# A change to a kernel

A Trainium2 kernel in raw Bass. Each change is traced through the code before it is run; then its result is given, and at the end why.

## The inputs

From the reference program:

~~~python
kernel_name = 'mk_recurrent_d1_jaxref_r2_96d178'
~~~

The reference program's inputs, by name, type and shape:

~~~text
L0_attn_x: float32 [8, 1024, 512]
L0_attn_local_qkv_w: float32 [512, 384]
L0_attn_sparse_qkv_w: float32 [512, 384]
L0_attn_memory_bank: float32 [64, 128]
L0_attn_memory_proj_w: float32 [512, 128]
L0_attn_mem_out_w: float32 [256, 128]
L0_attn_mem_out_b: float32 [128]
L0_attn_pred_in_w: float32 [512, 128]
L0_attn_pred_in_b: float32 [128]
L0_attn_pred1_w: float32 [128, 256]
L0_attn_pred1_b: float32 [256]
L0_attn_pred2_w: float32 [256, 128]
L0_attn_pred2_b: float32 [128]
L0_attn_warboss_w: float32 [512, 512]
L0_attn_warboss_b: float32 [512]
L0_ffn_w1: float32 [512, 2048]
L0_ffn_b1: float32 [2048]
L0_ffn_w2: float32 [2048, 512]
L0_ffn_b2: float32 [512]
~~~

## The kernel

This version passes the check below. Parts that the changes do not touch are left out, as marked.

~~~python
from contextlib import ExitStack
import concourse.bass as bass
from concourse import mybir
F32 = mybir.dt.float32
F32R = mybir.dt.float32r
I32 = mybir.dt.int32
ALU = mybir.AluOpType
ACT = mybir.ActivationFunctionType
AX_X = mybir.AxisListType.X
P = 128
B, S, D = 8, 1024, 512
HD, MEM = 128, 64
WIDTH = 2048
KT = D // P
HALF = 512
TILES = S // P
HTILES = HALF // P
CH = WIDTH // P
# ... lines 19 to 21 left out
SCALE = HD ** -0.5
EPS = 1e-5
# ... lines 24 to 30 stand in the diff
NJ = len(JOBS)
BANKS = 8
U_KS, U_KL, U_VL, U_VS = 0, 2, 4, 6
T_QL, T_QS, T_MEM, T_PRED = range(4)
def wait_alone(eng, sem, value, passed):
    eng.wait_ge(sem, value)
    eng.sem_inc(passed, 1)
# ... lines 38 to 41 left out
def build(nc, x, w, out):
    xnT_d = nc.dram_tensor("xnT_scratch", [2 * B, P, KT, 2, HALF], F32)
    kv_d = nc.dram_tensor("kv_scratch", [B, P, 8, 2, HALF], F32)
    tile_d = nc.dram_tensor("tile_scratch", [B * TILES, P, 2, 4, P], F32)
    ffn_d = nc.dram_tensor("ffn_scratch", [CH, P, 2, 2, D], F32)
    with ExitStack() as outer:
        def sb(name, shape, dt):
            return outer.enter_context(nc.sbuf_tensor(name, shape, dt))
# ... lines 50 to 70 stand in the diff
        def sem(name):
            return ctx.enter_context(nc.semaphore(name))
        wp_hi = sb("wp_hi", [P, KT, 8 * P], F32R)
        wp_lo = sb("wp_lo", [P, KT, 8 * P], F32R)
        sm = sb("sm", [P, 7, P], F32)
        sm_hi = sb("sm_hi", [P, 7, P], F32R)
        sm_lo = sb("sm_lo", [P, 7, P], F32R)
        bkT = sb("bkT", [P, 2, MEM], F32)
        bkT_s = sb("bkT_s", [P, 2, 2, MEM], F32R)
# ... lines 80 to 87 stand in the diff
        b_mo = sb("b_mo", [P, 1], F32)
        xin = sb("xin1", [P, HTILES, D], F32)
# ... lines 90 to 94 left out
        xn = sb("xn", [P, HTILES, D], F32)
# ... lines 96 to 107 left out
        we = sb("we", [P, HTILES, 2, MEM], F32)
# ... lines 109 to 112 left out
        ffn = sb("ffn", [P, 2, 2, D], F32R)
# ... lines 114 to 118 left out
        rows_in = sem("rows_in")
# ... lines 120 to 123 left out
        kv_l = sem("kv1_l")
        tiles_l = sem("tiles_l")
# ... lines 126 to 132 stand in the diff
        bkT_split = sem("bkT_split")
        bm_ps = sem("bm_ps")
# ... lines 135 to 152 left out
        sp_passed, pe_passed = sem("sp1_passed"), sem("pe_passed")
# ... lines 154 to 169 left out
        with nc.Block() as block:
            @block.sync
            def _(sp):
                sp.dma_start(xin[:, :, :], x[0, 0:HALF, :].rearrange("(t p) d -> p t d", p=P)).then_inc(x_in, 16)
# ... lines 174 to 176 left out
                for k in range(KT):
                    pairs = wp[:, k, 2 * P:8 * P].rearrange("p (i h n) -> p i h n", h=2, n=P)
                    for head, weights in enumerate((w["local_qkv_w"], w["sparse_qkv_w"])):
# ... lines 180 to 184 left out
                sp.dma_start(sm[:, 0:2, :], w["mem_out_w"].rearrange("(k p) n -> p k n", p=P)).then_inc(sm_in, 16)
                sp.dma_start(sm[:, 2:4, :], w["pred1_w"].rearrange("p (k n) -> p k n", k=2)).then_inc(sm_in, 16)
                sp.dma_start(sm[:, 4:6, :], w["pred2_w"].rearrange("(k p) n -> p k n", p=P)).then_inc(sm_in, 16)
                sp.dma_start(sm[0:MEM, 6, :], w["memory_bank"]).then_inc(sm_in, 16)
                sp.dma_start(b_pi[:, :], column("pred_in_b")).then_inc(sm_in, 16)
                sp.dma_start(b_p2[:, :], column("pred2_b")).then_inc(sm_in, 16)
                sp.dma_start(b_mo[:, :], column("mem_out_b")).then_inc(sm_in, 16)
# ... lines 192 to 200 stand in the diff
                sp.dma_start(xin[:, :, :], x[0, HALF:S, :].rearrange("(t p) d -> p t d", p=P)).then_inc(x_in, 16)
                def load_ffn(chunk):
                    raw = ffn[:, :, LOW, :].bitcast(F32)
                    sp.dma_start(raw[:, W1, :].rearrange("p (k n) -> p k n", n=P),
                                 w["w1"].rearrange("(k p) n -> p k n", p=P)[:, :, bass.ds(chunk * P, P)])\
                        .then_inc(ffn_in, 16)
                    sp.dma_start(raw[:, W2, :], w["w2"].rearrange("(c p) n -> p c n", p=P)
                                 [:, bass.ds(chunk, 1), :].rearrange("p c n -> p (c n)")).then_inc(ffn_in, 16)
                load_ffn(0)
                def steps(b):
                    for hh in range(2):
                        n = 2 * b + hh
                        nb = (b + 1) & (B - 1)
                        wait_alone(sp, xn_ready, n + 2, sp_passed)
                        sp.dma_start(xin[:, :, :],
                                     x[bass.ds(nb, 1), hh * HALF:(hh + 1) * HALF, :]
# ... lines 217 to 225 left out
                        wait_alone(sp, kv_l, 4 * n + 2, sp_passed)
                        store_kv(0)
                        wait_alone(sp, ffn_l, n + 1, sp_passed)
                        sp.dma_start(ffn_d[bass.ds(n, 1), :, :, :, :].rearrange("a p i s n -> p (a i s n)"),
                                     ffn[:, :, :, :].bitcast(F32).rearrange("p i s n -> p (i s n)")).then_inc(ffn_st, 16)
                        wait_alone(sp, tiles_l, 4 * n + 4, sp_passed)
                        sp.dma_start(tile_d[bass.ds(n * HTILES, HTILES), :, :, :, :]
# ... lines 233 to 235 left out
                        wait_alone(sp, ffn_st, 16 * n + 16, sp_passed)
                        load_ffn((n + 1) & (CH - 1))
                        wait_alone(sp, kv_l, 4 * n + 4, sp_passed)
                        store_kv(2)
                steps(0)
                with sp.Fori(1, B) as b:
                    steps(b)
                sp.wait_ge(xnT_st, 16 * 2 * B)
                sp.wait_ge(kv_st, 16 * 4 * B)
                sp.wait_ge(tiles_st, 16 * 2 * B)
                sp.wait_ge(ffn_st, 16 * 2 * B)
# ... lines 247 to 266 stand in the diff
                                    (ww_lo[:, k - KT, :], ww[:, k - KT, :], ww_hi[:, k - KT, :]))
                    pool.tensor_tensor(lo_, src, hi.bitcast(F32), ALU.subtract).then_inc(w_split, 1)
                def left(value, hi, ready):
                    pool.tensor_tensor(value, value.bitcast(F32), hi.bitcast(F32), ALU.subtract).then_inc(ready, 1)
                def steps(b):
                    for hh in range(2):
                        n = 2 * b + hh
                        for name, slot in (("ql", T_QL), ("qs", T_QS), ("kl", "kl"), ("ks", "ks"), ("p2", T_PRED),
# ... lines 275 to 278 left out
                            elif name in ("v01", "v23"):
                                c = slice(2 * P * slot, 2 * P * (slot + 1))
# ... lines 281 to 290 left out
            def _(act):
# ... lines 292 to 309 left out
                for k in range(KT):
                    nc.scalar.activation(ww_hi[:, k, :], ww[:, k, :], ACT.Copy).then_inc(w_h, 1)
# ... lines 312 to 383 left out
            def _(dve):
                def subtract(out, value, hi):
                    return nc.vector.tensor_tensor(out, value, hi.bitcast(F32), ALU.subtract)
                def layer_norm(n):
# ... lines 388 to 405 left out
                    for _ in range(NEWTON):
                        link(nc.vector.tensor_tensor(nt[:, :], rstd[:, :], rstd[:, :], ALU.mult))
                        link(nc.vector.tensor_tensor(nt[:, :], nt[:, :], var[:, :], ALU.mult))
                        link(nc.vector.scalar_tensor_tensor(out=rstd[:, :], in0=nt[:, :], scalar=1.5, in1=rstd[:, :],
                                                            op0=ALU.add, op1=ALU.mult))
                    for t in range(HTILES):
                        last = nc.vector.tensor_scalar(xn[:, t, :], xin[:, t, :], mv[:, t, 0:1],
                                                       rstd[:, t:t + 1], ALU.subtract, ALU.mult)
# ... lines 414 to 416 left out
                dve.wait_ge(consts, CONSTS)
                nc.vector.tensor_copy(sm_hi[:, :, :], sm[:, :, :]).then_inc(sm_split, 1)
                dve.wait_ge(sm_split, 1)
                subtract(sm_lo[:, :, :], sm[:, :, :], sm_hi[:, :, :]).then_inc(sm_split, 1)
                for k in range(KT):
                    dve.wait_ge(bank_read, k + 1)
                    subtract(xnT[:, 0, k, LOW, :], xnT32[:, k, :], xnT[:, 0, k, HI, :])\
                        .then_inc(xlo_ready, 1)
                dve.wait_ge(bkT_out, 1)
# ... lines 426 to 439 stand in the diff
                        n = 2 * b + hh
                        for name, slot in (("mp", XP), ("pi", PIN)):
                            dve.wait_ge(bank_read, done(n, name))
                            subtract(act_lo[:, slot, :], act32[:, slot, :], act_hi[:, slot, :]).then_inc(lo_ready, 1)
                        dve.wait_ge(job_done, done(n, "ms"))
                        part = ps[:, bank(hh, "ms"), :].rearrange("p (t i m) -> p t i m", i=2, m=MEM)
                        nc.vector.tensor_copy(mscore[:, :, :], part[:, :, 1, :]).then_inc(ms_step, 1)
                        dve.wait_ge(ms_step, 2 * n + 1)
                        nc.vector.tensor_tensor(mscore[:, :, :], mscore[:, :, :], part[:, :, 0, :], ALU.add)\
# ... lines 449 to 464 left out
                        subtract(act_hi[MEM:P, WT, :], act32[MEM:P, WT % 2, :], act_hi[MEM:P, WT, :]).then_inc(lo_ready, 1)
                        dve.wait_ge(ghi_ready, n + 1)
                        subtract(gelu_lo[:, :, :], gelu[:, :, :], gelu_hi[:, :, :]).then_inc(lo_ready, 1)
                        for k in range(KT):
                            dve.wait_ge(bank_read, done(n, f"tr{k}"))
                            subtract(xnT[:, 1 - hh, k, LOW, :], xnT32[:, k, :], xnT[:, 1 - hh, k, HI, :]).then_inc(xlo_ready, 1)
# ... lines 471 to 475 left out
            def _(pe):
# ... lines 477 to 481 left out
                pe.wait_ge(consts, CONSTS)
# ... lines 483 to 486 left out
                nc.tensor.transpose(ps[:, BANKS - 1, 0:MEM], sm[0:MEM, 6, :], ident[0:MEM, 0:MEM]).then_inc(bkT_ps, 1)
# ... lines 488 to 493 left out
                def steps(b):
                    for hh in range(2):
                        n = 2 * b + hh
                        for name in JOBS:
# ... lines 498 to 539 left out
                            elif name == "mo":
# ... lines 541 to 546 left out
                                last = nc.tensor.matmul(dst, bm_lo[0:MEM, :], act_hi[0:MEM, WT, :], start=False,
                                                        stop=True)
                            elif name in ("v01", "v23"):
                                v = slice(VL * P, (VS + 1) * P)
                                for tt in range(2):
                                    t = 2 * int(name == "v23") + tt
                                    c = slice(t * P, (t + 1) * P)
# ... lines 554 to 560 left out
                                last = transposes(int(name[2]), bk)
                            last.then_inc(job_done, 1)
# ... lines 563 to 569 stand in the diff
    with ExitStack() as ctx:
        def sb(name, shape, dt):
            return ctx.enter_context(nc.sbuf_tensor(name, shape, dt))
        def sem(name):
            return ctx.enter_context(nc.semaphore(name))
# ... lines 575 to 577 left out
        w1 = sb("w1s", [P, W1_RING, 2, D], F32R)
        w2 = sb("w2s", [P, W2_RING, 2, D], F32R)
# ... lines 580 to 596 left out
        pT_s = sb("pT_s", [P, TILES, 2, 2, P], F32R)
        at = sb("at", [P, 2 * P], F32)
        at_hi = sb("at_hi", [P, 2, 2 * P], F32R)
# ... lines 600 to 606 stand in the diff
        acc = ctx.enter_context(nc.psum_tensor("acc", [P, HTILES, D], F32))
        w1_in = [sem(f"w1_in{j}") for j in range(W1_RING)]
# ... lines 609 to 615 stand in the diff
        pT_h, pT_l = sem("pT_h"), sem("pT_l")
        at_h, at_l = sem("at_h"), sem("at_l")
        f1_done = sem("f1_done")
        f2_done = sem("f2_done")
        ffn_done = sem("ffn_done")
# ... lines 621 to 626 left out
        tanh_ready = sem("tanh_ready")
# ... lines 628 to 633 left out
        nml_ready = sem("nml_ready")
        masked = sem("masked")
# ... lines 636 to 647 stand in the diff
        with nc.Block() as block:
            @block.sync
            def _(sp):
                def load_w1(C, c):
                    if not known_first(C, W1_RING):
                        wait_alone(sp, f1_done, C - W1_RING + 1, sp_passed)
                    sp.dma_start(w1[:, c % W1_RING, :, :].bitcast(F32).rearrange("p s n -> p (s n)"),
                                 ffn_d[c % CH, :, W1, :, :].rearrange("p s n -> p (s n)"))\
                        .then_inc(w1_in[c % W1_RING], 16)
                def load_w2(C, c):
                    if not known_first(C, W2_RING):
                        wait_alone(sp, f2_done, C - W2_RING + 1, sp_passed)
                    sp.dma_start(w2[:, c % W2_RING, :, :].bitcast(F32).rearrange("p s n -> p (s n)"),
                                 ffn_d[c % CH, :, W2, :, :].rearrange("p s n -> p (s n)"))\
                        .then_inc(w2_in[c % W2_RING], 16)
                def load_kv(unit, src):
                    sp.dma_start(kv[:, unit:unit + 2, :, :].bitcast(F32).rearrange("p u s n -> p (u s n)"),
                                 kv_d[bass.ds(src, 1), :, unit:unit + 2, :, :]
                                 .rearrange("a p u s n -> p (a u s n)")).then_inc(kv_in[unit], 16)
                def load_xn(h, parity, src):
                    if not known_first(h, 2):
                        wait_alone(sp, f1_done, CH * (h - 1), sp_passed)
                    for k in range(KT):
                        sp.dma_start(xnT[:, parity, k, :, :].bitcast(F32).rearrange("p s n -> p (s n)"),
                                     xnT_d[bass.ds(src, 1), :, k, :, :].rearrange("a p s n -> p (a s n)"))\
                            .then_inc(xnT_in[parity][k], 16)
                def load_tl(m, T, src):
                    if not known_first(m, TL_RING):
                        wait_alone(sp, mix_done, m - TL_RING + 1, sp_passed)
                    sp.dma_start(tl[:, T % TL_RING, :, :, :].bitcast(F32).rearrange("p i s n -> p (i s n)"),
                                 tile_d[bass.ds(src, 1), :, :, :, :].rearrange("a p i s n -> p (a i s n)"))\
                        .then_inc(tl_in[T % TL_RING], 16)
                load_tl(0, 0, 0)
                load_kv(U_KS, 0)
                load_w1(0, 0)
                load_xn(0, 0, 0)
                load_w1(1, 1)
                load_kv(U_KL, 0)
# ... lines 686 to 698 stand in the diff
                                 gate[:, T % HTILES, :]).then_inc(out_st[T % HTILES], 16)
                def slots(b):
                    nb = (b + 1) & (B - 1)
                    for T in range(TILES):
                        m, C = b * TILES + T, b * BC + T * HC
                        c = T * HC
# ... lines 705 to 712 stand in the diff
                            load_kv(U_KS, nb)
                        if T == 0 and not known_first(b, 1):
                            wait_alone(sp, pv_done, m - 1, sp_passed)
                            load_kv(U_VL, b)
# ... lines 717 to 723 left out
                        if T == TILES - 1:
                            wait_alone(sp, sl_done, m + 1, sp_passed)
                            load_kv(U_KL, nb)
# ... lines 727 to 730 left out
                        if T == 0 and not known_first(b, 1):
                            wait_alone(sp, pv_done, m, sp_passed)
                            load_kv(U_VS, b)
                        load_w2(C + 5, c + 5)
                        if T % 2 == 0:
# ... lines 736 to 749 stand in the diff
            def _(act):
                def sparse_scores(m, parity):
                    act.wait_ge(ss_done, m + 1)
                    if not known_first(m, 2):
                        act.wait_ge(masked, m - 1)
                    nc.scalar.activation(sc[:, parity, :], scores[:, :], ACT.Copy, scale=SCALE).then_inc(sc_ready, 1)
                def chunk(C, c):
                    act.wait_ge(f1_done, C + 1)
                    if not known_first(C, 2):
                        act.wait_ge(h_l, C - 1)
                        act.wait_ge(f2_done, C - 1)
                    bias = b1[:, c % CH:c % CH + 1]
                    nc.scalar.activation(h32[:, c % 2, :], hid[:, :], ACT.Relu, bias=bias)
                    nc.scalar.activation(h_hi[:, c % 2, :], hid[:, :], ACT.Relu, bias=bias).then_inc(h_h, 1)
                def transposed(g, t):
                    i = 2 * g + t
                    act.wait_ge(tr_done, i + 1)
                    for j in range(2):
                        if not known_first(i, 1):
                            act.wait_ge(pT_l, 2 * i - 1 + j)
                        c = slice(j * 512, (j + 1) * 512)
# ... lines 771 to 774 left out
                def head_out(g, head):
                    act.wait_ge(pv_done, g + 1)
                    if not known_first(g, 1):
# ... lines 778 to 789 stand in the diff
                def sparse_exponents(m, T):
                    act.wait_ge(nms_ready, m + 1)
                    nc.scalar.activation(prob[:, 1 + T % 2, :], sc[:, T % 2, :], ACT.Exp,
                                         bias=nms[:, T % 2:T % 2 + 1]).then_inc(es_ready, 1)
                def local_probabilities(m):
                    act.wait_ge(nml_ready, m + 1)
                    nc.scalar.activation(prob[:, 0, :], scores[:, :], ACT.Exp, bias=nml[:, :], scale=SCALE,
                                         accum_out=sums[:, 0:1]).then_inc(el_ready, 1)
                    act.wait_ge(invl_ready, m + 1)
                    nc.scalar.activation(prob[:, 0, :], prob[:, 0, :], ACT.Copy, scale=inv[:, 0:1])\
                        .then_inc(pl_ready, 1)
                def slots(b):
                    for T in range(TILES):
                        m, C, c = b * TILES + T, b * BC + T * HC, T * HC
                        h = 2 * b + T // HTILES
                        some = not known_first(m, 1)
                        sparse_scores(m, T % 2)
                        chunk(C, c)
# ... lines 808 to 820 stand in the diff
                                head_out(m - 1, 1)
# ... lines 822 to 827 stand in the diff
                        if T % 2 == 1:
                            head_out(m - 1, 0)
                slots(0)
                with act.Fori(1, B) as b:
                    slots(b)
                last = B * TILES - 1
# ... lines 834 to 841 stand in the diff
                    return nc.gpsimd.tensor_tensor(out_, value, hi_.bitcast(F32), ALU.subtract).then_inc(ready, 1)
# ... lines 843 to 845 left out
                def transposed(g, t):
                    i = 2 * g + t
                    for j in range(2):
                        pool.wait_ge(pT_h, 2 * i + j + 1)
                        half = slice(j * HTILES, (j + 1) * HTILES)
# ... lines 851 to 855 left out
                def residual(m, T):
                    t = T % HTILES
                    pool.wait_ge(gate_ready, m + 1)
                    pool.wait_ge(mix_ready, m + 1)
# ... lines 860 to 867 stand in the diff
                        m, C, c = b * TILES + T, b * BC + T * HC, T * HC
                        some = not known_first(m, 1)
                        chunk(C, c)
                        if some:
                            transposed(m - 1, 0)
                        chunk(C + 1, c + 1)
                        if T % 2 == 0:
                            if some:
                                transposed(m - 1, 1)
                            chunk(C + 2, c + 2)
                            if some:
                                head_out(m - 1, 1)
                            if not known_first(m, HTILES):
                                residual(m - HTILES, T)
                        else:
                            if not known_first(m, HTILES):
# ... lines 884 to 890 left out
                with pool.Fori(1, B) as b:
                    slots(b)
                last = B * TILES - 1
                transposed(last, 0)
                transposed(last, 1)
                residual(last - 3, TILES - 4)
                head_out(last, 1)
                for T in range(HTILES + 1, TILES):
                    residual((B - 1) * TILES + T, T)
            @block.vector
            def _(dve):
                def apply_threshold(m, T):
                    dve.wait_ge(step, 1 + STEPS * (T + 1))
                    dve.wait_ge(es_ready, m + 1)
                    nc.vector.scalar_tensor_tensor(out=prob[:, 1 + T % 2, :], in0=sc[:, T % 2, :], scalar=kth[:, :],
                                                   in1=prob[:, 1 + T % 2, :], op0=ALU.is_ge, op1=ALU.mult,
# ... lines 907 to 918 stand in the diff
                        dve.wait_ge(prod_ready, m - 1)
                    nc.vector.scalar_tensor_tensor(out=mixed[:, t % 2, :], in0=o[:, :], scalar=0.5, in1=half_bias[:, :],
                                                   op0=ALU.mult, op1=ALU.add).then_inc(mix_ready, 1)
                def full_max(m):
# ... lines 923 to 925 left out
                    nc.vector.tensor_scalar(nml[:, :], mxl[:, :], -SCALE, None, ALU.mult).then_inc(nml_ready, 1)
                def full_inverse(m):
                    dve.wait_ge(el_ready, m + 1)
# ... lines 929 to 935 stand in the diff
                        return done[0]
# ... lines 937 to 940 left out
                    for r in range(ROUNDS):
                        own = slice(8 * r, 8 * r + 8)
                        dve.wait_ge(step, l_step)
                        l_step = count(nc.vector.max(top_l[:, own], larger[:, :]))
                        if r < ROUNDS_S:
# ... lines 946 to 955 stand in the diff
                            full_inverse(m)
# ... lines 957 to 963 left out
                        if r == 0:
                            nc.vector.tensor_scalar(nms[:, T % 2:T % 2 + 1], top_l[:, 0:1], -1.0, None, ALU.mult)\
# ... lines 966 to 969 left out
                                                           ALU.min))
# ... lines 971 to 979 stand in the diff
                        if not known_first(m, 1):
                            apply_threshold(m - 1, (T - 1) % TILES)
                        if T == 0:
                            if not known_first(m, 1):
# ... lines 984 to 987 left out
                slots(0)
# ... lines 989 to 995 stand in the diff
            def _(pe):
                def f1(C, c, h):
                    pe.wait_ge(w1_in[c % W1_RING], (16 // W1_RING) * (C - c % W1_RING) + 16)
                    if not known_first(C, 1):
                        pe.wait_ge(h_h, C)
                    r, parity = c % W1_RING, (c // CH) % 2
                    for k in range(KT):
                        if c % CH == 0:
                            pe.wait_ge(xnT_in[parity][k], 8 * (h - parity) + 16)
                        n = slice(k * P, (k + 1) * P)
                        last = product(nc, hid[:, :], w1[:, r, HI, n], w1[:, r, LOW, n],
                                       xnT[:, parity, k, HI, :], xnT[:, parity, k, LOW, :], k == 0, k == KT - 1)
                    last.then_inc(f1_done, 1)
                def f2(C, c, h):
                    pe.wait_ge(h_l, C + 1)
                    r = c % W2_RING
                    pe.wait_ge(w2_in[r], (16 // W2_RING) * (C - r) + 16)
# ... lines 1013 to 1027 stand in the diff
                                       tl[:, r, LOW, slot, :], kv[:, unit + j, HI, :], kv[:, unit + j, LOW, :],
                                       True, True)
                    last.then_inc(done, 1)
                def transposes(own):
                    for j in range(TILES):
                        last = nc.tensor.transpose(scores[:, j * P:(j + 1) * P], prob[:, own, j * P:(j + 1) * P],
                                                   ident[:, :])
                    last.then_inc(tr_done, 1)
                def head_out(g, unit):
                    for j in range(TILES):
                        if j % HTILES == 0:
                            pe.wait_ge(pT_l, 4 * g + 3 + j // HTILES)
                        u, c = unit + j // HTILES, slice((j % HTILES) * P, (j % HTILES + 1) * P)
                        last = product(nc, o[:, 0:2 * P], kv[:, u, HI, c], kv[:, u, LOW, c], pT_s[:, j, HI, :, :],
                                       pT_s[:, j, LOW, :, :], j == 0, j == TILES - 1)
                    last.then_inc(pv_done, 1)
                def mix(m, r):
                    n = slice((r % 2) * P, (r % 2 + 1) * P)
                    for j in range(2):
                        product(nc, o[:, :], at_hi[:, j, n], at_lo[:, j, n], ww_hi[:, j, :], ww_lo[:, j, :],
                                j == 0, False)
                    for j in (T_MEM, T_PRED):
                        last = product(nc, o[:, :], tl[:, r, HI, j, :], tl[:, r, LOW, j, :], ww_hi[:, j, :],
                                       ww_lo[:, j, :], False, j == T_PRED)
                    last.then_inc(mix_done, 1)
# ... lines 1053 to 1057 left out
                def slots(b):
                    for T in range(TILES):
                        m, C, c = b * TILES + T, b * BC + T * HC, T * HC
                        h, t = 2 * b + T // HTILES, T % HTILES
                        some = not known_first(m, 1)
# ... lines 1063 to 1079 left out
                        f1(C + 1, c + 1, h)
                        if T % 2 == 0:
                            if some:
# ... lines 1083 to 1086 left out
                            f1(C + 2, c + 2, h)
                            if some:
# ... lines 1089 to 1092 left out
                            if some:
                                if not known_first(m, 3):
                                    pe.wait_ge(mix_ready, m - 2)
                                if T == 2:
# ... lines 1097 to 1106 stand in the diff
                            f2(C, c, h)
                            if not known_first(m, 2):
                                pe.wait_ge(mix_ready, m - 2)
                                mix(m - 2, (T - 2) % TL_RING)
                            f1(C + 2, c + 2, h)
# ... lines 1112 to 1114 left out
                            f1(C + 3, c + 3, h)
                            if not known_first(m, 2):
                                pe.wait_ge(mix_ready, m - 1)
                            if T == 1:
                                pe.wait_ge(kv_in[U_VL], 16 * b + 16)
                            head_out(g, U_VL)
                        f2(C + 2, c + 2, h)
                slots(0)
                with pe.Fori(1, B) as b:
# ... lines 1124 to 1163 left out
~~~

## The check

Each version is built for the chip and then run in the instruction-level simulator with its race detector on. The run must end, and the outputs must be finite and agree with the reference within bounds. A version can fail by a data race, a semaphore race, a deadlock, NaN or inf, wrong values, a read of memory that it has not written, or a refusal by the build. The simulator fills memory that was never written with NaN and refuses most reads of bytes that still belong to an earlier tile.

## Change 1, to the kernel above

~~~diff
--- before.py
+++ after.py
@@ -24,7 +24,6 @@
 LOWEST, HIGHEST = -3.0e38, 3.0e38
 RSQRT_SEED = float(0x5F3759DF)
 NEWTON = 3
-LO_ROW = 32
 MP, PI, QL, QS, KL, KS, VL, VS = range(8)
 JOBS = ["mp", "pi", "ql", "ms", "p1a", "p1b", "qs", "wt", "kl", "ks", "p2",
         "tr0", "tr1", "tr2", "tr3", "mo", "v01", "v23"]
@@ -50,21 +49,20 @@
         ident = sb("ident", [P, P], F32)
         ww_hi = sb("ww_hi", [P, KT, D], F32R)
         ww_lo = sb("ww_lo", [P, KT, D], F32R)
-        rows = sb("rows", [P, D], F32R)
-        pick = sb("pick", [P, P], F32R)
+        b2 = sb("b2", [P, D], F32)
         half_bias = sb("half_bias", [P, D], F32)
         b1 = sb("b1", [P, CH], F32)
-        stage1(nc, x, w, xnT_d, kv_d, tile_d, ffn_d, ident, ww_hi, ww_lo, rows, pick, half_bias, b1)
-        stage2(nc, x, xnT_d, kv_d, tile_d, ffn_d, ident, ww_hi, ww_lo, rows, pick, half_bias, b1, out)
+        stage1(nc, x, w, xnT_d, kv_d, tile_d, ffn_d, ident, ww_hi, ww_lo, b2, half_bias, b1)
+        stage2(nc, x, xnT_d, kv_d, tile_d, ffn_d, ident, ww_hi, ww_lo, b2, half_bias, b1, out)
 HI, LOW = 0, 1
 W1, W2 = 0, 1
-def stage1(nc, x, w, xnT_d, kv_d, tile_d, ffn_d, ident, ww_hi, ww_lo, rows, pick, half_bias, b1):
+def stage1(nc, x, w, xnT_d, kv_d, tile_d, ffn_d, ident, ww_hi, ww_lo, b2, half_bias, b1):
     XP, PIN, WT = range(3)
     LO = ["xp", "pin", "wt", "gelu"]
     KV_SLOT = {"ks": 0, "kl": 1}
     PER = 2 * NJ
     SM_LOADS = 9
-    CONSTS = 7
+    CONSTS = 3
     with ExitStack() as ctx:
         def sb(name, shape, dt):
             return ctx.enter_context(nc.sbuf_tensor(name, shape, dt))
@@ -80,8 +78,6 @@
         bm = sb("bm", [P, P], F32)
         bm_hi = sb("bm_hi", [P, P], F32R)
         bm_lo = sb("bm_lo", [P, P], F32R)
-        pick32 = sb("pick32", [P, P], F32)
-        rows32 = sb("rows32", [P, D], F32)
         b_pi = sb("b_pi", [P, 1], F32)
         b_p1 = sb("b_p1", [P, 2], F32)
         b_p2 = sb("b_p2", [P, 1], F32)
@@ -126,7 +122,6 @@
         consts = sem("consts")
         w_h = sem("w_h")
         w_split = sem("w_split")
-        rows_h = sem("rows_h")
         sm_split = sem("sm_split")
         bkT_ps = sem("bkT_ps")
         bkT_out = sem("bkT_out")
@@ -192,9 +187,7 @@
                 with nc.allow_non_contiguous_dma(reason="biases by column"):
                     sp.dma_start(b_p1[:, :], w["pred1_b"].rearrange("(k p) -> p k", p=P)).then_inc(sm_in, 16)
                     sp.dma_start(b1[:, :], w["b1"].rearrange("(k p) -> p k", p=P)).then_inc(sm_in, 16)
-                sp.wait_ge(consts, 1)
-                for row in (0, LO_ROW):
-                    sp.dma_start(rows32[row:row + 1, :], w["b2"].rearrange("(a n) -> a n", a=1)).then_inc(rows_in, 16)
+                sp.dma_start(b2[:, :], w["b2"].partition_broadcast(P)).then_inc(rows_in, 16)
                 sp.dma_start(half_bias[:, :], w["warboss_b"].partition_broadcast(P)).then_inc(rows_in, 16)
                 sp.dma_start(ww[:, :, :], w["warboss_w"].rearrange("(k p) n -> p k n", p=P)).then_inc(ww_in, 16)
                 sp.wait_ge(xn_ready, 1)
@@ -247,20 +240,12 @@
                 sp.wait_ge(ffn_in, 32 * (2 * B + 1))
             @block.gpsimd
             def _(pool):
-                pool.memset(rows32[:, :], 0.0).then_inc(consts, 1)
+                pool.memset(sm[MEM:P, 6, :], 0.0).then_inc(consts, 1)
                 pool.wait_ge(consts, 1)
-                pool.memset(sm[MEM:P, 6, :], 0.0).then_inc(consts, 1)
+                pool.memset(ident[:, :], 0.0).then_inc(consts, 1)
                 pool.wait_ge(consts, 2)
-                pool.memset(ident[:, :], 0.0).then_inc(consts, 1)
-                pool.wait_ge(consts, 3)
-                pool.memset(pick32[:, :], 0.0).then_inc(consts, 1)
-                pool.wait_ge(consts, 4)
                 pool.affine_select(out=ident[:, :], in_=ident[:, :], compare_op=ALU.not_equal, fill=1.0,
                                    base=0, pattern=[[-1, P]], channel_multiplier=1).then_inc(consts, 1)
-                for i, row in enumerate((0, LO_ROW)):
-                    pool.wait_ge(consts, 5 + i)
-                    pool.affine_select(out=pick32[:, :], in_=pick32[:, :], compare_op=ALU.not_equal, fill=1.0,
-                                       base=-row, pattern=[[0, P]], channel_multiplier=1).then_inc(consts, 1)
                 for k in range(2 * KT):
                     pool.wait_ge(w_h, k + 1)
                     lo_, src, hi = ((wp_lo[:, k, :], wp[:, k, :], wp_hi[:, k, :]) if k < KT else
@@ -426,14 +411,8 @@
                 subtract(bkT_s[:, 1, :, :], bkT[:, :, :], bkT_s[:, 0, :, :]).then_inc(bkT_split, 1)
                 dve.wait_ge(bm_out, 1)
                 subtract(bm_lo[:, :], bm[:, :], bm_hi[:, :]).then_inc(bm_split, 1)
-                dve.wait_ge(rows_in, 16 * 3)
-                dve.wait_ge(consts, CONSTS)
-                nc.vector.tensor_copy(pick[:, :], pick32[:, :])
+                dve.wait_ge(rows_in, 16 * 2)
                 nc.vector.tensor_scalar(half_bias[:, :], half_bias[:, :], 0.5, None, ALU.mult)
-                nc.vector.tensor_copy(rows[:, :], rows32[:, :]).then_inc(rows_h, 1)
-                dve.wait_ge(rows_h, 1)
-                lo_rows = slice(LO_ROW, 2 * LO_ROW)
-                subtract(rows[lo_rows, :], rows32[lo_rows, :], rows[lo_rows, :])
                 layer_norm(1)
                 def steps(b):
                     for hh in range(2):
@@ -563,7 +542,7 @@
                 steps(0)
                 with pe.Fori(1, B) as b:
                     steps(b)
-def stage2(nc, x, xnT_d, kv_d, tile_d, ffn_d, ident, ww_hi, ww_lo, rows, pick, half_bias, b1, out):
+def stage2(nc, x, xnT_d, kv_d, tile_d, ffn_d, ident, ww_hi, ww_lo, b2, half_bias, b1, out):
     HC = CH // HTILES
     BC = 2 * CH
     W1_RING, W2_RING, TL_RING = 2, 4, 4
@@ -600,7 +579,8 @@
         at_lo = sb("at_lo", [P, 2, 2 * P], F32R)
         mixed = sb("mixed", [P, 2, D], F32)
         gate = sb("gate", [P, HTILES, D], F32)
-        xin = sb("xin", [P, D], F32)
+        xin = sb("xin", [P, 2, D], F32)
+        th = sb("th", [P, D], F32)
         scores = ctx.enter_context(nc.psum_tensor("scores", [P, S], F32))
         hid = ctx.enter_context(nc.psum_tensor("hid", [P, HALF], F32))
         o = ctx.enter_context(nc.psum_tensor("o", [P, D], F32))
@@ -609,7 +589,7 @@
         w2_in = [sem(f"w2_in{j}") for j in range(W2_RING)]
         kv_in = {U_KS: sem("ks_in"), U_KL: sem("kl_in"), U_VL: sem("vl_in"), U_VS: sem("vs_in")}
         xnT_in = [[sem(f"xnT_in{j}{k}") for k in range(KT)] for j in range(2)]
-        xr_in = sem("xr_in")
+        xr_in = [sem(f"xr_in{j}") for j in range(2)]
         tl_in = [sem(f"tl_in{j}") for j in range(TL_RING)]
         out_st = [sem(f"out_st{t}") for t in range(HTILES)]
         h_h, h_l = sem("h_h"), sem("h_l")
@@ -636,12 +616,14 @@
         invs_ready = sem("invs_ready")
         invl_ready = sem("invl_ready")
         gate_ready = sem("gate_ready")
+        sum_ready = sem("sum_ready")
         mix_ready = sem("mix_ready")
         prod_ready = sem("prod_ready")
         fin_ready = sem("fin_ready")
         sp_passed, dve_passed = sem("sp_passed"), sem("dve_passed")
-        R_GATES = 2
-        R_MAX, R_INVERSE, R_MIX = (5, 3), (6, 4), (11, 7)
+        R_SUMS, R_GATE = 2, 4
+        R_MAX, R_INVERSE = (5, 3), (6, 4)
+        R_MIX_EVEN, R_MIX_ODD = 1, 7
         STEPS = 2 + (2 * ROUNDS - 1) + (2 * ROUNDS_S - 1) + 2
         def known_first(v, least):
             return isinstance(v, int) and v < least
@@ -686,13 +668,11 @@
                 for c in range(W2_RING - 1):
                     load_w2(c, c)
                 load_tl(1, 1, 1)
-                load_kv(U_VL, 0)
-                load_kv(U_VS, 0)
                 def load_x(m, b, T):
-                    if not known_first(m, 1):
-                        wait_alone(sp, fin_ready, m, sp_passed)
-                    sp.dma_start(xin[:, :], x[bass.ds(b, 1), T * P:(T + 1) * P, :]
-                                 .rearrange("a p n -> p (a n)")).then_inc(xr_in, 16)
+                    if not known_first(m, 2):
+                        wait_alone(sp, fin_ready, m - 1, sp_passed)
+                    sp.dma_start(xin[:, T % 2, :], x[bass.ds(b, 1), T * P:(T + 1) * P, :]
+                                 .rearrange("a p n -> p (a n)")).then_inc(xr_in[T % 2], 16)
                 def store(m, b, T):
                     wait_alone(sp, fin_ready, m + 1, sp_passed)
                     sp.dma_start(out[bass.ds(b, 1), T * P:(T + 1) * P, :].rearrange("a p n -> p (a n)"),
@@ -705,8 +685,8 @@
                         def finished():
                             if not known_first(m, HTILES):
                                 store(m - 4, b if T >= 4 else b - 1, (T - 4) % TILES)
-                            if not known_first(m, HTILES - 1):
-                                load_x(m - 3, b if T >= 3 else b - 1, (T - 3) % TILES)
+                            if not known_first(m, 2):
+                                load_x(m - 2, b if T >= 2 else b - 1, (T - 2) % TILES)
                             load_tl(m + 2, T + 2, m + 2 if T < TILES - 2 else nb * TILES + T + 2 - TILES)
                         if T == TILES - 1:
                             wait_alone(sp, ss_done, m + 1, sp_passed)
@@ -736,14 +716,17 @@
                             finished()
                         load_w1(C + 5, c + 5)
                         load_w2(C + 6, c + 6)
+                        if T == 0 and known_first(b, 1):
+                            load_kv(U_VL, 0)
+                            load_kv(U_VS, 0)
                 slots(0)
                 with sp.Fori(1, B) as b:
                     slots(b)
                 for T in range(HTILES, TILES):
                     m = (B - 1) * TILES + T
                     store(m, B - 1, T)
-                    if T < TILES - 1:
-                        load_x(m + 1, B - 1, T + 1)
+                    if T < TILES - 2:
+                        load_x(m + 2, B - 1, T + 2)
                 for t in range(HTILES):
                     sp.wait_ge(out_st[t], 16 * 2 * B)
             @block.scalar
@@ -778,12 +761,12 @@
                         act.wait_ge(at_l, g)
                     nc.scalar.activation(at[:, :], o[:, 0:2 * P], ACT.Copy)
                     nc.scalar.activation(at_hi[:, head, :], o[:, 0:2 * P], ACT.Copy).then_inc(at_h, 1)
-                def gates(h):
-                    for t in range(HTILES):
-                        act.wait_ge(ffn_done, HTILES * h + t + 1)
-                        if not known_first(h, 1):
-                            act.wait_ge(out_st[t], 16 * h)
-                        nc.scalar.activation(gate[:, t, :], acc[:, t, :], ACT.Tanh, scale=0.5).then_inc(tanh_ready, 1)
+                def gates(m, t):
+                    act.wait_ge(sum_ready, m + 1)
+                    if not known_first(m, 1):
+                        act.wait_ge(gate_ready, m)
+                    nc.scalar.activation(th[:, :], gate[:, t, :], ACT.Tanh,
+                                         scale=0.5).then_inc(tanh_ready, 1)
                 def sparse_probabilities(m, own):
                     act.wait_ge(invs_ready, m + 1)
                     nc.scalar.activation(prob[:, own, :], prob[:, own, :], ACT.Copy, scale=inv[:, 1:2]).then_inc(ps_ready, 1)
@@ -808,13 +791,13 @@
                         if some:
                             sparse_probabilities(m - 1, 1 + (T - 1) % 2)
                             transposed(m - 1, 0)
-                        if T % HTILES == 0 and some:
-                            gates(h - 1)
                         chunk(C + 1, c + 1)
                         if T % 2 == 0:
                             if some:
                                 transposed(m - 1, 1)
                             sparse_exponents(m, T)
+                            if not known_first(m, HTILES):
+                                gates(m - HTILES, T % HTILES)
                             chunk(C + 2, c + 2)
                             local_probabilities(m)
                             if some:
@@ -822,6 +805,8 @@
                         else:
                             sparse_exponents(m, T)
                             local_probabilities(m)
+                            if not known_first(m, HTILES):
+                                gates(m - HTILES, T % HTILES)
                             chunk(C + 2, c + 2)
                             transposed(m - 1, 1)
                         chunk(C + 3, c + 3)
@@ -834,8 +819,11 @@
                 sparse_probabilities(last, 1 + last % 2)
                 transposed(last, 0)
                 transposed(last, 1)
-                gates(2 * B - 1)
+                for t in range(2):
+                    gates(last - HTILES + 1 + t, t)
                 head_out(last, 1)
+                for t in range(2, HTILES):
+                    gates(last - HTILES + 1 + t, t)
             @block.gpsimd
             def _(pool):
                 def lo(out_, value, hi_, ready):
@@ -860,8 +848,8 @@
                     nc.gpsimd.tensor_tensor(gate[:, t, :], gate[:, t, :], mixed[:, t % 2, :], ALU.mult)\
                         .then_inc(prod_ready, 1)
                     pool.wait_ge(prod_ready, m + 1)
-                    pool.wait_ge(xr_in, 16 * m + 16)
-                    nc.gpsimd.tensor_tensor(gate[:, t, :], gate[:, t, :], xin[:, :], ALU.add)\
+                    pool.wait_ge(xr_in[T % 2], 8 * (m - T % 2) + 16)
+                    nc.gpsimd.tensor_tensor(gate[:, t, :], gate[:, t, :], xin[:, T % 2, :], ALU.add)\
                         .then_inc(fin_ready, 1)
                 def slots(b):
                     for T in range(TILES):
@@ -907,12 +895,19 @@
                                                    accum_out=sums[:, 1:2]).then_inc(masked, 1)
                     dve.wait_ge(masked, m + 1)
                     nc.vector.reciprocal(inv[:, 1:2], sums[:, 1:2]).then_inc(invs_ready, 1)
-                def gates(h):
+                def sums_of_half(h):
                     for t in range(HTILES):
-                        dve.wait_ge(tanh_ready, HTILES * h + t + 1)
-                        nc.vector.scalar_tensor_tensor(out=gate[:, t, :], in0=gate[:, t, :], scalar=1.0,
-                                                       in1=acc[:, t, :], op0=ALU.add, op1=ALU.mult)\
-                            .then_inc(gate_ready, 1)
+                        if t < HTILES - 1:
+                            dve.wait_ge(ffn_done, (HTILES - 1) * h + t + 1)
+                        else:
+                            dve.wait_ge(f2_done, CH * (h + 1))
+                        if not known_first(h, 1):
+                            dve.wait_ge(out_st[t], 16 * h)
+                        nc.vector.tensor_tensor(gate[:, t, :], acc[:, t, :], b2[:, :], ALU.add).then_inc(sum_ready, 1)
+                def gates(m, t):
+                    dve.wait_ge(tanh_ready, m + 1)
+                    nc.vector.scalar_tensor_tensor(out=gate[:, t, :], in0=th[:, :], scalar=1.0, in1=gate[:, t, :],
+                                                   op0=ALU.add, op1=ALU.mult).then_inc(gate_ready, 1)
                 def mix(m, t):
                     dve.wait_ge(mix_done, m + 1)
                     if not known_first(m, 2):
@@ -929,7 +924,7 @@
                     nc.vector.reciprocal(inv[:, 0:1], sums[:, 0:1]).then_inc(invl_ready, 1)
                 def search(m, T, b):
                     done = [1 + STEPS * T]
-                    r_max, r_inverse, r_mix = R_MAX[T % 2], R_INVERSE[T % 2], R_MIX[T % 2]
+                    r_max, r_inverse = R_MAX[T % 2], R_INVERSE[T % 2]
                     def count(ins):
                         ins.then_inc(step, 1)
                         done[0] += 1
@@ -946,10 +941,15 @@
                             own_s = slice(1 + 8 * r, 9 + 8 * r)
                             dve.wait_ge(step, s_step)
                             s_step = count(nc.vector.max(top_s[:, own_s], smaller[:, :]))
-                        if r == r_mix and not known_first(m, 2):
-                            mix(m - 2, (T - 2) % HTILES)
-                        if r == R_GATES:
-                            gates_of_half(m, T, b)
+                        if T % 2 == 1 and not known_first(m, 2):
+                            if r == R_MIX_EVEN:
+                                mix(m - 3, (T - 3) % HTILES)
+                            if r == R_MIX_ODD:
+                                mix(m - 2, (T - 2) % HTILES)
+                        if r == R_SUMS and T % HTILES == 0 and not known_first(m, 1):
+                            sums_of_half(2 * b + T // HTILES - 1)
+                        if r == R_GATE and not known_first(m, HTILES):
+                            gates(m - HTILES, T % HTILES)
                         if r == r_max:
                             full_max(m)
                         if r == r_inverse:
@@ -971,9 +971,6 @@
                     dve.wait_ge(step, merged)
                     count(nc.vector.tensor_reduce(kth[:, :], ranked[:, :], AX_X, ALU.max))
                     assert done[0] == 1 + STEPS * (T + 1)
-                def gates_of_half(m, T, b):
-                    if T % HTILES == 0 and not known_first(m, 1):
-                        gates(2 * b + T // HTILES - 1)
                 def slots(b):
                     for T in range(TILES):
                         m = b * TILES + T
@@ -989,7 +986,9 @@
                 with dve.Fori(1, B) as b:
                     slots(b)
                 apply_threshold(B * TILES - 1, TILES - 1)
-                gates(2 * B - 1)
+                sums_of_half(2 * B - 1)
+                for t in range(HTILES):
+                    gates((B - 1) * TILES + HTILES + t, t)
                 mix(B * TILES - 2, HTILES - 2)
                 mix(B * TILES - 1, HTILES - 1)
             @block.tensor
@@ -1013,15 +1012,14 @@
                     start = c % CH == 0
                     for t in range(HTILES):
                         if start and not known_first(C, 1):
-                            pe.wait_ge(gate_ready, HTILES * (h - 1) + t + 1)
+                            pe.wait_ge(sum_ready, HTILES * (h - 1) + t + 1)
                         last = product(nc, acc[:, t, :], h_hi[:, c % 2, t * P:(t + 1) * P],
                                        h_lo[:, c % 2, t * P:(t + 1) * P], w2[:, r, HI, :], w2[:, r, LOW, :],
-                                       start, False)
+                                       start, c % CH == CH - 1)
                         if t == HTILES - 1:
                             last.then_inc(f2_done, 1)
-                        if c % CH == CH - 1:
-                            nc.tensor.matmul(acc[:, t, :], pick[:, :], rows[:, :], start=False, stop=True)\
-                                .then_inc(ffn_done, 1)
+                        elif c % CH == CH - 1:
+                            last.then_inc(ffn_done, 1)
                 def head_scores(r, slot, unit, done):
                     for j in range(2):
                         last = product(nc, scores[:, j * 512:(j + 1) * 512], tl[:, r, HI, slot, :],
@@ -1097,10 +1095,10 @@
                                     pe.wait_ge(kv_in[U_VS], 16 * b + 16)
                                 head_out(g, U_VS)
                             f2(C + 1, c + 1, h)
+                            f1(C + 3, c + 3, h)
                             if some:
                                 pe.wait_ge(at_l, g + 1)
                                 mix(m - 2, (T - 2) % TL_RING)
-                            f1(C + 3, c + 3, h)
                         else:
                             pe.wait_ge(pT_h, 4 * g + 2)
                             head_scores(T % TL_RING, T_QL, U_KL, sl_done)
~~~

### Trace

1. The hunks, in diff order.
 - `LO_ROW`, `rows`, `pick` go; `b2 [P, D]` F32 arrives in the outer stack. `CONSTS` goes from 7 to 3.
 - Stage 1 loses `pick32`, `rows32`, `rows_h`. SP loads `b2` with a broadcast on `rows_in`. The Pool memset chain is shortened. DVE waits `rows_in` 32 instead of 48 and drops its copies.
 - Stage 2: `xin` becomes `[P, 2, D]`, `th [P, D]` is new, `xr_in` becomes two semaphores, `sum_ready` is new. The round constants become `R_SUMS, R_GATE = 2, 4` and `R_MIX_EVEN, R_MIX_ODD = 1, 7`.
 - SP: the first `U_VL`/`U_VS` loads move to the end of slot 0; `load_x` runs two tiles ahead.
 - ACT: `gates(m, t)` runs once per slot, from `gate` into `th`.
 - Pool: `residual` reads `xin[:, T % 2, :]`.
 - DVE: `sums_of_half`, a per-tile `gates`, and mixes in odd slots only.
 - PE: `f2` drops the bias matmul, waits `sum_ready`, and moves `ffn_done`; `mix` follows `f1(C + 3)` in even slots.

2. Constants. Do the Pool increments still match the waits? The memset of `sm[MEM:P, 6, :]` gives 1, the memset of `ident` gives 2, the `affine_select` gives 3. The Pool waits are 1 and 2, and PE and DVE wait for `CONSTS` = 3. The select waits for 2, so the memset it reads has completed. The counts agree.

3. `b2`. Who writes it before the first read? `sp.dma_start(b2[:, :], w["b2"].partition_broadcast(P)).then_inc(rows_in, 16)` and the `half_bias` load bring `rows_in` to 32. DVE waits `16 * 2`, the full total of both loads, so both have landed. The only stage 2 reader is `sums_of_half`, also on DVE, later in its order. The removed `consts` wait of this hunk guarded only `pick32`; an earlier DVE wait on `consts` remains.

4. Operands and space. `tensor_tensor(gate, acc, b2, ALU.add)` has one PSUM tensor input, the most VectorE may take. The other new reads are of SBUF. ScalarE writes `th` in SBUF. Net growth in stage 2 is 4 KiB less 512 bytes per partition; the total cannot be formed, since many allocations are left out.

5. `xin` counts. In stage 2, `load_x(m - 2)` starts at m = 2 with tile 0. `residual(0)` waits `xr_in[0]` for 16, `residual(2)` for 8·2 + 16 = 32, `residual(1)` on `xr_in[1]` for 16, and `residual(63)` for 8·62 + 16 = 512, that is 32 loads. Slot reuse: `load_x(2)` waits `fin_ready` 1, the end of `residual(0)`. Each semaphore has one load in flight, and no early completion can fill another's count.

6. `f2` and the sums. With CH = 16, `f2(15)` increments `ffn_done` for t = 0, 1, 2 and `f2_done` for t = 3. `sums_of_half(0)` waits `ffn_done` 1, 2, 3 and `f2_done` 16. Those increments come from the last product of each bank, on completion. `f2(16)` waits `sum_ready` 1 to 4 before its `start` matmuls overwrite the banks. That closes the accumulator reuse; `acc` is read by nothing after the sum.

7. DVE mixes. m = 1 skips through `known_first(m, 2)`. m = 3 does `mix(0)` at round 1 and `mix(1)` at round 7; m = 5 does 2 and 3; m = 63 does 60 and 61; the tail does 62 and 63. Does PE starve? At m = 5 PE's first `mix_ready` wait is m - 2 = 3, met by `mix(2)` at round 1 of that slot, whose PE mix came in slot 4. PE's later wait is 4, met by `mix(3)` at round 7. That works provided DVE reaches round 7.

8. The per-tile gate at m = 4, an even slot. ACT order: `sparse_exponents`, `gates(0, 0)`, `chunk(C + 2, ...)`, `local_probabilities`. DVE order: sums at round 2, gates at round 4, maximum at 5, inverse at 6. ACT waits `sum_ready` 1, met at round 2, and issues the tanh; DVE at round 4 waits `tanh_ready` 1. Nothing ahead of ACT's gate needs a DVE step after round 4. Slot 4 proceeds.

9. The per-tile gate at m = 5, an odd slot. `R_MAX, R_INVERSE = (5, 3), (6, 4)`, so `r_max` = 3 and `r_inverse` = 4, while `R_GATE` is 4 too. The loop body prints `if r == R_GATE and not known_first(m, HTILES): gates(m - HTILES, T % HTILES)` ahead of `if r == r_inverse: full_inverse(m)`. So in round 4 DVE issues `gates(1, 1)` first, with `dve.wait_ge(tanh_ready, m + 1)`, that is 2.

10. Can ACT bring `tanh_ready` to 2 beforehand? ACT's odd branch is `sparse_exponents(m, T)`, `local_probabilities(m)`, then `gates(m - HTILES, T % HTILES)`. Up to slot 4 it has issued one tanh, so the count is 1. Inside `local_probabilities(5)` stands `act.wait_ge(invl_ready, m + 1)`, that is 6. The printed increment of `invl_ready` is the reciprocal in `full_inverse`, once per tile; tiles 0 to 4 give 5. The sixth is `full_inverse(5)`, which DVE issues only after `gates(1, 1)`.

11. Does another path break the circle? DVE round 3 runs `full_max(5)` and gives `nml_ready`, so ACT gets through its exponent and raises `el_ready` to 6, then stops at `invl_ready` 6. DVE stands at `tanh_ready` 2. A wait stands in its engine's instruction stream; ScalarE and VectorE queues are strict FIFO in the Trainium skill on PSUM, so neither engine can take the later instruction first. The tanh increments come only from ACT's `gates`. The cycle is closed: ACT needs DVE's inverse, DVE needs ACT's tanh.

12. Is it schedule dependent? No: b = 0 is unrolled with integer m, and `known_first(5, 4)` is false, so both gate calls are emitted. Every run that reaches slot 5 stops there.

13. Remaining places. `th` is guarded by ACT's wait on `gate_ready` m for the previous reader. `gate[:, t, :]` reuse is guarded by `out_st[t]` at 16·h. The `U_VL` and `U_VS` loads end slot 0, where SP needs `f1_done` 4 and `f2_done` 3; the printed PE slot 0 issues `f1(3)` and `f2(2)`, and head 0's value read comes in slot 1 behind `kv_in[U_VL]`. In the tail, ACT's gates are issued with no DVE inverse pending, so that part would finish.

14. Weighing: the buffer guards checked close, and no printed line gives an earlier race or a refusal. The circle between `tanh_ready` and `invl_ready` in tile 5 is certain on every schedule. The forecast is that DVE and ACT stop there and the run never ends.

Verdict before the run: it deadlocks (chance of passing: 3 in 100).

### Result

The version deadlocked.

~~~text
DeadlockException: Deadlock detected!
simulate(): machine quiescent with 34 timeline(s) still parked — deadlock:
  core 0 I-2385: parked on SemWait { wait: SyncWait { sync_type: semaphore, id: 201, ant_name: Some("fin_ready"), wait_mode: sem_ge_imm, wait_value: Some(2), wait_reg: None }, receive_overhead_ns: 0 }
  core 0 I-3275: parked on SemWait { wait: SyncWait { sync_type: semaphore, id: 196, ant_name: Some("invl_ready"), wait_mode: sem_ge_imm, wait_value: Some(6), wait_reg: None }, receive_overhead_ns: 8 }
  core 0 I-4162: parked on SemWait { wait: SyncWait { sync_type: semaphore, id: 197, ant_name: Some("gate_ready"), wait_mode: sem_ge_imm, wait_value: Some(2), wait_reg: None }, receive_overhead_ns: 8 }
  core 0 I-5239: parked on SemWait { wait: SyncWait { sync_type: semaphore, id: 185, ant_name: Some("tanh_ready"), wait_mode: sem_ge_imm, wait_value: Some(2), wait_reg: None }, receive_overhead_ns: 7 }
[cut]
~~~

## Trying a fix

Steps 9 to 11 found this circle: the message parks I-3275 on `invl_ready` 6 and I-5239 on `tanh_ready` 2. The repair must put the gate behind `full_inverse` in odd slots; `R_GATE` 5 does so, while even slots keep their tanh ahead of `full_max`.

~~~diff
--- before.py
+++ after.py
@@ -622,5 +622,5 @@
         fin_ready = sem("fin_ready")
         sp_passed, dve_passed = sem("sp_passed"), sem("dve_passed")
-        R_SUMS, R_GATE = 2, 4
+        R_SUMS, R_GATE = 2, 5
         R_MAX, R_INVERSE = (5, 3), (6, 4)
         R_MIX_EVEN, R_MIX_ODD = 1, 7
~~~

In tile 5 the inverse at round 4 now releases ACT, whose tanh meets the gate at round 5; `mix(3)` at round 7 still follows the gate that `prod_ready` 2 needs. In even slots gate and maximum share round 5, but the gate is printed first and ACT's tanh precedes `local_probabilities`. Later halves and the tail were never reached, and left-out lines there could hide a second fault. Passing is likely. Chance of passing: 86 in 100.

The patched version passed the check.

The run confirms that the gate behind `full_inverse` ends the deadlock and that the later halves and the tail, which the forecast left open, finish (simulator only, not run on a chip). The patch cures the fault and keeps the change; even slots, which did not need it, also get their gate one round later. The gate did not have to move on VectorE, as the try says it must: putting `gates` ahead of `local_probabilities` in ScalarE's odd branch would also make the two orders agree (read from the code).

## Why change 1 failed

The rule comes from the code: an engine's waits are met in issue order, so two engines lock when each waits, ahead of the increment that it owes in one exchange, for the increment that the other owes in the other exchange. Before the change VectorE's gates in the slots ran at round 2, and only where `T % HTILES == 0`; in those even slots ScalarE also had `gates` ahead of `local_probabilities`, so the orders agreed.

A chip would hang too (not run): the Trainium skill on hangs names unsatisfiable semaphore waits as a cause.

The trace in hindsight. The cause named is the real one, and steps 9 to 11 decided it. Step 11 takes it that `full_max(5)` completes, though part of that function is left out; ScalarE's parked wait for the inverse confirms that it had passed `nml_ready`. Step 3 is wrong that the removed `consts` wait guarded only `pick32`: its count also took in Pool's memset of `rows32`, and VectorE's earlier wait for the same `CONSTS` already covered both, so the removal is safe all the same. The tail of step 13 was not reached in the failing run; the patched version runs through it, keeps the rest of the change and passes.

To carry over. When an exchange between two engines is added or moved where another exchange between them stands, compare the issue order of both on each engine, for each branch with its own constants.
